# Hybrid transformer with two attention paths, MLP layers and mixture-of-experts blocks

A Trainium2 kernel in raw Bass, and a series of changes to it. Each change is traced through the code, then its result is given.

The tokens are held in SBUF as eight groups of 512 columns, in the buffers `X` and `A`, and seven phases of kinds A, M, F and B update them. The function `walk` gives the tensor, scalar, vector and GpSimd engines one common order of pieces: in each slot of a step, the main pieces of a group, then `post` stages of the group before, then `pre` stages of the group after. Each engine's `Counts` adds up the events of the pieces passed so far, and `c.wait` turns that count into a semaphore target, with a term in the loop index inside `Fori`. Every phase ends for a group with a vector-engine add into `X` or `A`, which increments `S["added"]`. The sync engine loads constants and weights and, in the last phase, stores each group of `X` once `S["added"]` has reached its target.

## The inputs

The reference program's inputs, by name, type and shape:

~~~text
L0_attn_a_x: float32 [16, 256, 128]
L0_attn_a_ln1_g: float32 [2, 128]
L0_attn_a_ln1_b: float32 [2, 128]
L0_attn_a_ln2_g: float32 [2, 128]
L0_attn_a_ln2_b: float32 [2, 128]
L0_attn_a_wq: float32 [2, 128, 128]
L0_attn_a_bq: float32 [2, 128]
L0_attn_a_wk: float32 [2, 128, 128]
L0_attn_a_bk: float32 [2, 128]
L0_attn_a_wv: float32 [2, 128, 128]
L0_attn_a_bv: float32 [2, 128]
L0_attn_a_wo: float32 [2, 128, 128]
L0_attn_a_w1: float32 [2, 128, 512]
L0_attn_a_b1: float32 [2, 512]
L0_attn_a_w2: float32 [2, 512, 128]
L0_attn_b_Wq: float32 [128, 128]
L0_attn_b_Wk: float32 [128, 128]
L0_attn_b_Wv: float32 [128, 128]
L0_attn_b_Wfc: float32 [128, 128]
L0_attn_b_bfc: float32 [128]
L0_attn_b_gamma: float32 [128]
L0_attn_b_beta: float32 [128]
L0_ffn_w12: float32 [8, 256, 128]
L0_ffn_w3: float32 [8, 128, 128]
L0_ffn_shared_w1: float32 [512, 128]
L0_ffn_shared_w2: float32 [512, 128]
L0_ffn_shared_w3: float32 [128, 512]
L0_ffn_router_w: float32 [8, 128]
L0_ffn_expert_bias: float32 [8]
~~~

## The kernel

This version passes the check below. Parts that the changes do not touch are left out, as marked.

~~~python
from contextlib import ExitStack
import numpy as np
import concourse.bass as bass
from concourse import mybir
F32 = mybir.dt.float32
F32R = mybir.dt.float32r
ACT = mybir.ActivationFunctionType
ALU = mybir.AluOpType
AX_X = mybir.AxisListType.X
P = 128
BATCH, SEQ, D = 16, 256, 128
LAYERS, HEADS, DH, ROT = 2, 2, 64, 32
HID_A = 512
EXPERTS, TOP_K, ROUTED_H, HID_S = 8, 2, 128, 512
GT = 512
GROUPS = BATCH * SEQ // GT
TILES = GT // P
EPS = 1e-5
SIG = 1.702
SCALE_B = 1.0 / float(np.sqrt(D))
MASKED = -3.0e38
W_LAYER = 4 * D + 2 * HID_A
W_Q, W_K, W_V, W_O, W_1, W_2 = 0, D, 2 * D, 3 * D, 4 * D, 4 * D + HID_A
W_B = LAYERS * W_LAYER
W_F = W_B + 4 * D
FTILES = HID_S // P + EXPERTS
SHARED = HID_S // P
W_R = W_F + FTILES * 3 * D
W_COLS = W_R + EXPERTS
V_GB = 4 * LAYERS
V_BIAS = V_GB + 2
BIASES = 7 * LAYERS + 1
V_COLS = V_BIAS + BIASES
C_ID, C_FK, C_FQ, C_MASK, C_TIE = 0, P, P + SEQ, P + 2 * SEQ, P + 3 * SEQ
C_COLS = C_TIE + EXPERTS * EXPERTS
SEL_R = EXPERTS * P
SEL_COLS = SEL_R + P
PHASES = [("A", 0), ("M", 0), ("A", 1), ("M", 1), ("F", 0), ("B", 0), ("F", 1)]
UNROLL = 2
MAIN = {
# ... lines 41 to 44 left out
def hidden_slots(n, shared):
    return [[("H" if t < shared else "R", t)] * (t < n) + [("X", t - 1)] * (1 <= t <= n)
            + [("Y", t - 2)] * (t >= 2) + [("G", t)] * (shared <= t < n) for t in range(n + 2)]
MAIN["M"] = hidden_slots(HID_A // P, HID_A // P)
MAIN["F"] = hidden_slots(FTILES, SHARED)
POST_SLOT = {
    ("A", "A"): [0, 0, 1, 2, 3, 4, 5, 6, 7, 8],
    ("A", "M"): [0, 0, 0, 1, 1, 1, 1, 1, 3, 3],
    ("B", "F"): [0, 0, 0, 0, 1, 1, 1, 1, 3, 3],
    ("B", "B"): [0, 0, 1, 1, 2, 2, 3, 4, 4, 5],
}
POST_LATE = [0, 0, 0, 0, 0, 0, 0, 0, 1, 1]
PRE_SLOT = {
    ("A", "A"): [0, 1, 2, 3, 4, 5, 6, 7, 8, 9, 10, 11, 11],
    ("A", "M"): [0, 1, 2, 3, 4],
    ("M", "M"): [0, 1, 2, 3, 4],
    ("M", "A"): [0, 1, 2, 3, 4, 5, 5, 5, 5, 5, 5, 5, 5],
    ("M", "F"): [0, 1, 2, 3, 4, 5, 5, 5, 5, 5, 5, 5],
    ("F", "F"): [1, 2, 3, 4, 5, 6, 6, 7, 8, 10, 11, 12],
    ("F", "B"): [1, 2, 3, 4, 5, 6, 7, 8, 9, 10, 11, 12, 13],
    ("B", "B"): [1, 2, 2, 3, 3, 4, 4, 4, 4, 5, 5, 5, 5],
    ("B", "F"): [1, 2, 2, 3, 3, 4, 4, 5, 5, 5, 5, 5],
}
POST_STAGES = 10
PRE_STAGES = {"A": 13, "M": 5, "F": 12, "B": 13}
_NORM = {0: dict(ln=1), 1: dict(ln=3, dev=1), 2: dict(xn=1), 3: dict(xT=1), 4: dict(xh=1, xl=1)}
_LAST = {7: dict(ysb=1), 8: dict(yT=1), 9: dict(added=1)}
EVENTS = {
    "A": {"S": dict(s=1, smax=1, p=1), "T": dict(pT=1, ph=1, pl=1), "V": dict(pv=1)},
    "B": {"S": dict(s=1, smax=4, p=1), "T": dict(pT=1, ph=1, pl=1), "V": dict(pv=1)},
    "M": {"H": dict(h=1, u=1), "X": dict(hh=1, hl=1), "Y": dict(y=1)},
    "F": {"H": dict(h=1, u=1, f=1), "R": dict(h=1, u=1, v1=1), "G": dict(gb=1, f=1),
          "X": dict(hh=1, hl=1), "Y": dict(y=1)},
}
POST_EVENTS = {
    "A": {0: dict(oc=1, rec=1, rpad=2), 1: dict(rT=1), 2: dict(rs=1), 3: dict(rb=1), 4: dict(of=1),
          5: dict(oh=1, ol=1), 6: dict(y=1), **_LAST},
    "M": _LAST,
    "F": _LAST,
    "B": {0: dict(oc=1, rec=1), 1: dict(oT=1), 2: dict(w=1, ln=1), 3: dict(ln=3, dev=1, wn=1),
          4: dict(wT=1), 5: dict(oh=1, ol=1), 6: dict(y=1), **_LAST},
}
PRE_EVENTS = {
    "A": {**_NORM, 5: dict(q=1), 6: dict(qf=1), 7: dict(qh=1, ql=1, k=1), 8: dict(kf=1),
          9: dict(kh=1, kl=1, v=1), 10: dict(vT=1), 11: dict(vt=1), 12: dict(vh=1, vl=1)},
    "M": _NORM,
    "F": {**_NORM, 5: dict(lg=1), 6: dict(z=3), 7: dict(zs=1), 8: dict(sc=2, dif=1),
          9: dict(gate=5), 10: dict(gT=1), 11: dict(gs=1)},
    "B": {**_NORM, 5: dict(q=1), 6: dict(qh=1, ql=1), 7: dict(k=1), 8: dict(kh=1, kl=1),
          9: dict(v=1), 10: dict(vT=1), 11: dict(vt=1), 12: dict(vtok=1, vh=1, vl=1)},
}
SEMS = sorted({n for t in (EVENTS, POST_EVENTS, PRE_EVENTS) for k in t.values() for e in k.values()
               for n in e})
def per_group(kind):
    total = dict.fromkeys(SEMS, 0)
    for events in ([EVENTS[kind][what] for slot in MAIN[kind] for what, _ in slot]
                   + [POST_EVENTS[kind].get(n, {}) for n in range(POST_STAGES)]
                   + [PRE_EVENTS[kind].get(n, {}) for n in range(PRE_STAGES[kind])]):
        for name, by in events.items():
            total[name] += by
    return total
class Counts:
    def __init__(self, eng, sems):
        self.eng, self.sems = eng, sems
        self.before = dict.fromkeys(SEMS, 0)
        self.turn, self.per = None, {}
    def wait(self, name, plus=0):
        n = self.before[name] + plus
        if self.turn is not None:
            self.eng.wait_ge(self.sems[name], self.turn * (UNROLL * self.per[name]) + n)
        elif n > 0:
            self.eng.wait_ge(self.sems[name], n)
    def passed(self, events):
        for name, by in events.items():
            self.before[name] += by
def walk(c, main, post, pre):
    def piece(fn, events, phase, g, what):
        fn(phase, g, what)
        c.passed(events)
    def step(ph, g, prev, nxt):
        kind = PHASES[ph][0]
        for slot, pieces in enumerate(MAIN[kind]):
            for what in pieces:
                piece(main, EVENTS[kind][what[0]], PHASES[ph], g, what)
            if prev:
                for stage, at in enumerate(POST_SLOT.get((prev[0], kind), POST_LATE)):
                    if at == slot:
                        piece(post, POST_EVENTS[prev[0]].get(stage, {}), prev, g - 1, stage)
            if nxt:
                for stage, at in enumerate(PRE_SLOT[(kind, nxt[0])]):
                    if at == slot:
                        piece(pre, PRE_EVENTS[nxt[0]].get(stage, {}), nxt, g + 1, stage)
    for stage in range(PRE_STAGES[PHASES[0][0]]):
        piece(pre, PRE_EVENTS[PHASES[0][0]].get(stage, {}), PHASES[0], Group(0), stage)
    for ph, me in enumerate(PHASES):
        step(ph, Group(0), PHASES[ph - 1] if ph else None, me)
        before = dict(c.before)
        turns = (GROUPS - 2) // UNROLL
        c.per = per_group(me[0])
        with c.eng.Fori(0, turns) as i:
            c.turn = i
            for j in range(UNROLL):
                step(ph, Group(1 + j, i), me, me)
            c.turn = None
        for name in SEMS:
            assert c.before[name] == before[name] + UNROLL * c.per[name]
            c.before[name] = before[name] + turns * UNROLL * c.per[name]
# ... lines 152 to 154 left out
class Group:
    def __init__(self, n, turn=None):
        self.n, self.turn = n, turn
    def __add__(self, k):
        if self.turn is None:
            return Group((self.n + k) % GROUPS)
        return Group(self.n + k, self.turn)
    def __sub__(self, k):
        return self + (-k)
    @property
    def odd(self):
        return self.n % 2
    def at(self, size):
        return self.n * size if self.turn is None else self.turn * (UNROLL * size) + self.n * size
def hybrid_kernel(nc, x, weights, vecs, ebias, consts, selectors, out):
    with ExitStack() as ctx:
        def sb(name, shape, dt=F32):
            return ctx.enter_context(nc.sbuf_tensor(name, shape, dt))
        def sem(name):
            return ctx.enter_context(nc.semaphore(name))
        psum = ctx.enter_context(nc.psum_tensor("psum", [P, 8, GT], F32))
# ... lines 176 to 182 left out
        X = sb("X", [P, GROUPS * GT])
        A = sb("A", [P, GROUPS * GT])
# ... lines 185 to 195 left out
        def work(n, k=1):
            return stage[:, n * GT:(n + k) * GT]
# ... lines 198 to 238 left out
        S = {name: sem("s_" + name) for name in SEMS}
        x_in = [sem(f"x_in{g}") for g in range(GROUPS)]
        w_in = [sem(f"w_in{n}") for n in range(4)]
        c_in, const_r, bias_mm, bias_sum, folded, w_hi, w_lo_dve, w_lo_pool, ln0, dev0, pt_zero, stored = (
            sem(n) for n in ("c_in", "const_r", "bias_mm", "bias_sum", "folded", "w_hi", "w_lo_dve",
                             "w_lo_pool", "ln0", "dev0", "pt_zero", "stored"))
        x_v = x.rearrange("b (t p) d -> p (b t) d", p=P)
        out_v = out.rearrange("b (t p) d -> p (b t) d", p=P)
        X3 = X[:, :].rearrange("p (t d) -> p t d", d=D)
        CHUNKS = [(0, W_LAYER), (W_LAYER, W_B), (W_B, W_F), (W_F, W_COLS)]
        BIAS_OF = []
        for l in range(LAYERS):
            BIAS_OF += [(l * W_LAYER + w, 4 * l + 1) for w in (W_Q, W_K, W_V)]
            BIAS_OF += [(l * W_LAYER + W_1 + n * P, 4 * l + 3) for n in range(HID_A // P)]
        BIAS_OF.append((W_B + 3 * D, V_GB + 1))
        def W(col, n=P):
            return wh[:, col:col + n], wl[:, col:col + n]
        def state(phase):
            return A if phase[0] in "AM" else X
        def tiles(ap):
            return ap.rearrange("p (t d) -> p t d", t=TILES)
        block = ctx.enter_context(nc.Block())
        @block.sync
        def _(sp):
            sp.dma_start(con[:, :], consts).then_inc(c_in, 16)
            sp.dma_start(A[0:2 * EXPERTS, 0:SEL_COLS], selectors).then_inc(c_in, 16)
            sp.dma_start(vec[:, :], vecs).then_inc(c_in, 16)
            sp.dma_start(eb[:, :], ebias.partition_broadcast(P)).then_inc(c_in, 16)
            for n, (a, b) in enumerate(CHUNKS):
                sp.dma_start(stage[:, a:b], weights[:, a:b]).then_inc(w_in[n], 16)
            before = (len(PHASES) - 1) * GROUPS
            with sp.Fori(0, GROUPS) as g:
                sp.wait_ge(S["added"], g + (before + 1))
                sp.dma_start(out_v[:, bass.ds(g * TILES, TILES), :],
                             X3[:, bass.ds(g * TILES, TILES), :]).then_inc(stored, 16)
            sp.wait_ge(stored, 16 * GROUPS)
        @block.tensor
        def _(eng):
            c = Counts(eng, S)
            mm, turn = nc.tensor.matmul, nc.tensor.transpose
            def product(to, w, hi, lo, start=True, stop=True):
                mm(to, w[0], hi, start=start, stop=False)
                mm(to, w[0], lo, start=False, stop=False)
                return mm(to, w[1], hi, start=False, stop=stop)
            def turn4(to, src):
                for t in range(TILES):
                    ins = turn(to[:, t * P:(t + 1) * P], src[:, t * P:(t + 1) * P], ident)
                return ins
            def turn4_r(to, src, m):
                for t in range(TILES):
                    ins = turn(to[0:m, t * P:(t + 1) * P].bitcast(F32R), src[:, t, :], id_r[:, :])
                return ins
            def free_t(kind):
                for name in ("xl", "added") + (("w", "ol") if kind == "B" else ()):
                    c.wait(name)
            eng.wait_ge(c_in, 64)
# ... lines 295 to 300 left out
            ins.then_inc(bias_mm, 1)
            eng.wait_ge(const_r, 4)
            eng.wait_ge(bias_sum, 1)
            eng.wait_ge(w_lo_dve, 3)
            eng.wait_ge(w_lo_pool, 1)
            def main(phase, g, piece):
# ... lines 307 to 370 left out
                if what == "Y":
                    if i == 0:
                        c.wait("ysb")
                    less = -1 if i < n_tiles - 1 else 0
                    c.wait("hh", less)
                    c.wait("hl", less)
                    col = (layer * W_LAYER + W_2 + i * P) if kind == "M" else W_F + (3 * i + 2) * D
                    product(bank_y, W(col), hh[:, i % 4], hl[:, i % 4], start=(i == 0),
                            stop=(i == n_tiles - 1)).then_inc(S["y"], 1)
            def post(phase, g, n):
                kind, layer = phase
                if kind == "A" and n == 1:
                    c.wait("rpad")
                    c.wait("vh")
                    c.wait("vl")
                    turn4_r(bank_j, rpad, 2 * HEADS).then_inc(S["rT"], 1)
                if kind == "A" and n == 3:
                    c.wait("rs")
                    mm(bank_j, sel_r[:, :], rs[:, :], start=True, stop=True).then_inc(S["rb"], 1)
                if kind == "B" and n == 1:
                    c.wait("oc")
                    free_t(kind)
                    turn4(bank_t, oc).then_inc(S["oT"], 1)
                if kind == "B" and n == 4:
                    c.wait("wn")
                    free_t(kind)
                    turn4(bank_t, wn).then_inc(S["wT"], 1)
                if kind in "AB" and n == 6:
                    c.wait("oh")
                    c.wait("ol")
                    c.wait("ysb")
                    col = layer * W_LAYER + W_O if kind == "A" else W_B + 3 * D
                    product(bank_y, W(col), oh[:, :], ol[:, :]).then_inc(S["y"], 1)
                if n == 8:
                    c.wait("ysb")
                    free_t(kind)
                    turn4(bank_t, ysb).then_inc(S["yT"], 1)
            def pre(phase, g, n):
                (kind, layer), p = phase, g.odd
# ... lines 410 to 442 left out
        def _(eng):
            c = Counts(eng, S)
            act = nc.scalar.activation
            for g in range(GROUPS):
                eng.dma_start(X3[:, TILES * g:TILES * (g + 1), :],
                              x_v[:, TILES * g:TILES * (g + 1), :]).then_inc(x_in[g], 16)
# ... lines 449 to 451 left out
                    eng.wait_ge(folded, n + 1)
                act(wh[:, a:b], stage[:, a:b], ACT.Copy).then_inc(w_hi, 1)
            eng.wait_ge(bias_sum, 3)
            def main(phase, g, piece):
                (kind, layer), (what, i), p = phase, piece, g.odd
                if what == "S":
                    b, h = (i // HEADS, i % HEADS) if kind == "A" else (i, 0)
                    c.wait("smax", EVENTS[kind]["S"]["smax"])
                    c.wait("pT")
                    for qt in range(2):
                        acc = sums[:, p, 2 * b + qt, h:h + 1]
                        if kind == "A":
                            cols = slice(qt * SEQ, (qt + 1) * SEQ)
                            ins = act(prob[i % 2][:, cols], bank_s[i % 2][:, cols], ACT.Exp,
                                      bias=nmax[:, i, qt:qt + 1], scale=1.0, accum_out=acc)
                        else:
                            cols = slice(0, P) if qt == 0 else slice(P, 3 * P)
                            ins = act(prob[i % 2][:, cols], sm[i % 2][:, cols], ACT.Exp,
                                      bias=nmax[:, i, qt:qt + 1], scale=1.0, accum_out=acc)
                    ins.then_inc(S["p"], 1)
                if what == "T":
                    c.wait("pT", 1)
                    c.wait("pv", -1)
                    if kind == "A":
                        act(hh[:, i % 2], bank_p[i % 2], ACT.Copy).then_inc(S["ph"], 1)
                    else:
                        act(hh[:, i % 2, P:], bank_p[i % 2][:, 0:3 * P], ACT.Copy).then_inc(S["ph"], 1)
                if what in "HR":
                    c.wait("h", 1)
                    if kind == "M":
                        c.wait("hl")
                        col = 7 * layer + 3 + i
                        act(f[i % 2], bank_h[i], ACT.Silu, bias=bias[:, col:col + 1],
                            scale=SIG).then_inc(S["u"], 1)
                    else:
                        act(u[i % 2], bank_h1[i % 2], ACT.Silu).then_inc(S["u"], 1)
                if what == "X":
                    if kind == "M":
                        c.wait("u", -1 if i + 1 < HID_A // P else 0)
                    else:
                        c.wait("f", -1 if i + 1 < SHARED else 0)
                    act(hh[:, i % 4], f[i % 2], ACT.Copy).then_inc(S["hh"], 1)
            def post(phase, g, n):
                kind, layer = phase
                if kind in "AB" and n == 0:
                    c.wait("pv")
                    c.wait("of" if kind == "A" else "oT")
                    act(oc, bank_o, ACT.Copy).then_inc(S["oc"], 1)
                if kind == "A" and n == 2:
                    c.wait("rT")
                    act(rs[:, :], bank_j[0:2 * HEADS, :], ACT.Copy).then_inc(S["rs"], 1)
                if kind == "A" and n == 5:
                    c.wait("of")
                    act(oh[:, :], of, ACT.Copy).then_inc(S["oh"], 1)
                if kind == "B" and n == 5:
                    c.wait("wT")
                    act(oh[:, :], bank_t, ACT.Copy).then_inc(S["oh"], 1)
                if n == 7:
                    c.wait("y")
                    c.wait("yT")
                    if kind == "B":
                        act(ysb, bank_y, ACT.Identity, bias=bias[:, BIASES - 1:BIASES],
                            scale=1.0).then_inc(S["ysb"], 1)
                    else:
                        act(ysb, bank_y, ACT.Copy).then_inc(S["ysb"], 1)
            def pre(phase, g, n):
                (kind, layer), p = phase, g.odd
# ... lines 519 to 527 left out
                if kind == "B" and n == 6:
                    c.wait("q")
                    act(qh[:, p], bank_j, ACT.Copy, scale=SCALE_B).then_inc(S["qh"], 1)
                if kind == "B" and n == 8:
                    c.wait("k")
                    act(kh[:, p], bank_j, ACT.Copy).then_inc(S["kh"], 1)
                if kind in "AB" and n == 10:
                    c.wait("v")
                    c.wait("vt")
                    if kind == "A":
                        act(vT, bank_j, ACT.Identity, bias=bias[:, 7 * layer + 2:7 * layer + 3],
                            scale=1.0).then_inc(S["vT"], 1)
                    else:
                        act(vT, bank_j, ACT.Copy).then_inc(S["vT"], 1)
                if kind == "A" and n == 12:
                    c.wait("vt")
                    act(vh[:, p, :, 0:4:3, :],
                        bank_j.rearrange("p (t h d) -> p t h d", t=TILES, h=HEADS),
                        ACT.Copy).then_inc(S["vh"], 1)
                if kind == "B" and n == 12:
                    c.wait("vt")
                    c.wait("w")
                    c.wait("hl")
                    act(vtok[p], bank_j, ACT.Copy).then_inc(S["vtok"], 1)
                    act(vh[:, p, :, 0:2, :],
                        bank_j.rearrange("p (t h d) -> p t h d", t=TILES, h=HEADS),
                        ACT.Copy).then_inc(S["vh"], 1)
                if kind == "F" and n == 7:
                    c.wait("z")
                    act(zs[:, :], zz[:, :], ACT.Silu).then_inc(S["zs"], 1)
                if kind == "F" and n == 11:
                    c.wait("gT")
                    act(gs[p][:, :], bank_j[0:2 * EXPERTS, :], ACT.Copy).then_inc(S["gs"], 1)
            walk(c, main, post, pre)
        @block.vector
        def _(eng):
            c = Counts(eng, S)
            v = nc.vector
            def stats(src, name_sem):
                for t in range(TILES):
                    ins = v.bn_stats(bst[:, t, :], src(t))
                return ins.then_inc(name_sem, 1)
            def moments(name_sem, wait):
                v.tensor_tensor(mo[:, :, 0], bst[:, :, 1], bst[:, :, 4], ALU.add)
                v.tensor_tensor(mo[:, :, 1], bst[:, :, 1], bst[:, :, 4], ALU.subtract)
                v.tensor_tensor(mo[:, :, 2], bst[:, :, 2], bst[:, :, 5], ALU.add).then_inc(name_sem, 1)
                wait(1)
                v.tensor_scalar(mean[:, :], mo[:, :, 0], 0.5, None, ALU.mult)
                v.scalar_tensor_tensor(out=mo[:, :, 3], in0=mo[:, :, 1], scalar=0.25, in1=mo[:, :, 1],
                                       op0=ALU.mult, op1=ALU.mult)
                v.tensor_scalar(mo[:, :, 4], mo[:, :, 2], 1.0 / D, EPS, ALU.mult,
                                ALU.add).then_inc(name_sem, 1)
                wait(2)
                v.tensor_tensor(vare[:, :], mo[:, :, 3], mo[:, :, 4], ALU.add).then_inc(name_sem, 1)
            def normalize(dst, src):
                for t in range(TILES):
                    ins = v.tensor_scalar(dst(t), src(t), mean[:, t:t + 1], rstd[:, t:t + 1],
                                          ALU.subtract, ALU.mult)
                return ins
            eng.wait_ge(c_in, 64)
            v.tensor_copy(id_r[:, :], ident).then_inc(const_r, 1)
            v.tensor_copy(sel_e[:, :, :].rearrange("k e m -> k (e m)"),
                          A[0:2 * EXPERTS, 0:SEL_R]).then_inc(const_r, 1)
            v.tensor_copy(sel_r[:, :], A[0:2 * HEADS, SEL_R:SEL_COLS]).then_inc(const_r, 1)
            eng.wait_ge(const_r, 4)
            for z in (vh, vl):
                v.memset(z[:, :, :, :, :].rearrange("p a t h d -> p (a t h d)").bitcast(F32), 0.0)
            for g in range(GROUPS):
                eng.wait_ge(x_in[g], 16)
                def tile(ap):
                    return lambda t: ap[:, g * GT + t * D:g * GT + (t + 1) * D]
# ... lines 599 to 607 left out
            for l in range(LAYERS):
                cols = bias[:, 7 * l + 3:7 * l + 7]
                v.tensor_scalar(cols, cols, SIG, None, ALU.mult).then_inc(bias_sum, 1)
            for l in range(LAYERS):
                for col, n, gcol in ((W_Q, 3 * D, 4 * l), (W_1, HID_A, 4 * l + 2)):
# ... lines 613 to 615 left out
            w = stage[:, W_B + 3 * D:W_F]
            v.tensor_scalar(w, w, vec[:, V_GB:V_GB + 1], None, ALU.mult).then_inc(folded, 1)
            for n, (a, b) in enumerate(CHUNKS[:3]):
                eng.wait_ge(w_hi, n + 1)
# ... lines 620 to 624 left out
            eng.wait_ge(bias_sum, 3)
            eng.wait_ge(ln0, 5 * GROUPS)
            def main(phase, g, piece):
                (kind, layer), (what, i), p = phase, piece, g.odd
                if what == "S":
                    if kind == "B" and i == 0 and g.turn is None and g.n == 0:
                        c.wait("y")
                        v.memset(hh[:, 0:2, 0:P].bitcast(F32), 0.0).then_inc(pt_zero, 1)
                        v.memset(hl[:, 0:2, 0:P].bitcast(F32), 0.0).then_inc(pt_zero, 1)
                    c.wait("s", 1)
                    if kind == "A":
                        v.tensor_reduce(nmax[:, i, :], bank_s[i % 2].rearrange("p (q k) -> p q k", q=2),
                                        AX_X, ALU.max, negate=True).then_inc(S["smax"], 1)
                    else:
# ... lines 639 to 644 left out
                        for qt, (dst, _, _) in enumerate(parts):
                            c.wait("smax", qt + 1)
                            v.tensor_reduce(nmax[:, i, qt:qt + 1], dst, AX_X, ALU.max,
                                            negate=True).then_inc(S["smax"], 1)
# ... lines 649 to 654 left out
                if kind == "F" and what == "H":
                    c.wait("u", 1)
                    c.wait("hl")
                    v.tensor_tensor(f[i % 2], u[i % 2], bank_h2[i % 2], ALU.mult).then_inc(S["f"], 1)
                if what == "R":
# ... lines 660 to 662 left out
                if what == "G":
                    c.wait("v1")
                    c.wait("gb", 1)
                    c.wait("hl", -1)
                    v.tensor_tensor(f[i % 2], v1[i % 2], bank_g, ALU.mult).then_inc(S["f"], 1)
            def post(phase, g, n):
                (kind, layer), p = phase, g.odd
                if kind in "AB" and n == 0:
                    c.wait("p")
                    heads = HEADS if kind == "A" else 1
                    v.reciprocal(rec[:, :, 0:heads], sums[:, p, :, 0:heads]).then_inc(S["rec"], 1)
                    if kind == "A":
                        c.wait("rec", 1)
                        c.wait("rT")
                        v.tensor_copy(rpad[:, :, 0:2], rec[:, :, :]).then_inc(S["rpad"], 1)
                        c.wait("rpad", 1)
                        v.tensor_tensor(rpad[:, :, 2:4], rec[:, :, :], rpad[:, :, 0:2].bitcast(F32),
                                        ALU.subtract).then_inc(S["rpad"], 1)
                if kind == "A" and n == 4:
                    c.wait("oc")
                    c.wait("rb")
                    c.wait("ol")
                    v.tensor_tensor(of, oc, bank_j, ALU.mult).then_inc(S["of"], 1)
                if kind == "B" and n == 2:
                    c.wait("oT")
                    c.wait("rec")
                    c.wait("vtok")
                    c.wait("wn")
                    for t in range(TILES):
                        cols = slice(t * P, (t + 1) * P)
                        ins = v.scalar_tensor_tensor(out=wsum[:, cols], in0=bank_t[:, cols],
                                                     scalar=rec[:, t, 0:1], in1=vtok[p][:, cols],
                                                     op0=ALU.mult, op1=ALU.add)
                    ins.then_inc(S["w"], 1)
                    c.wait("w", 1)
                    stats(lambda t: wsum[:, t * P:(t + 1) * P], S["ln"])
                if kind == "B" and n == 3:
                    c.wait("ln")
                    moments(S["ln"], lambda n: c.wait("ln", n))
                    c.wait("dev", 1)
                    c.wait("wT")
                    normalize(lambda t: wn[:, t * P:(t + 1) * P],
                              lambda t: wsum[:, t * P:(t + 1) * P]).then_inc(S["wn"], 1)
                if kind == "B" and n == 5:
                    c.wait("oh", 1)
                    v.tensor_tensor(ol[:, :], bank_t, oh[:, :].bitcast(F32),
                                    ALU.subtract).then_inc(S["ol"], 1)
                if n == 9:
                    c.wait("yT")
                    mine = state(phase)[:, bass.ds(g.at(GT), GT)]
                    if kind == "M":
                        ins = v.scalar_tensor_tensor(out=mine, in0=bank_t, scalar=1.0 / SIG, in1=mine,
                                                     op0=ALU.mult, op1=ALU.add)
                        if layer == LAYERS - 1:
                            ins.then_inc(ln0, 1)
                            last_add(g)
                        else:
                            ins.then_inc(S["added"], 1)
                    else:
                        v.tensor_tensor(mine, mine, bank_t, ALU.add).then_inc(S["added"], 1)
            def last_add(g):
                n = 5 * GROUPS + 1
                if g.turn is not None:
                    eng.wait_ge(ln0, g.turn * UNROLL + (n + g.n))
                else:
                    eng.wait_ge(ln0, n + g.n)
                xs, as_ = (z[:, bass.ds(g.at(GT), GT)] for z in (X, A))
                v.tensor_tensor(xs, xs, as_, ALU.add).then_inc(S["added"], 1)
            def pre(phase, g, n):
                (kind, layer), p = phase, g.odd
                src = lambda t: state(phase)[:, bass.ds(g.at(GT) + t * D, D)]
                if n == 0:
                    c.wait("added")
                    c.wait("xn")
                    stats(src, S["ln"])
# ... lines 738 to 814 left out
        def _(eng):
            c = Counts(eng, S)
            def rest(dst, whole, hi, sem_):
                nc.gpsimd.tensor_tensor(dst, whole, hi.bitcast(F32), ALU.subtract).then_inc(sem_, 1)
            def inverse_deviation(sem_):
                nc.gpsimd.tensor_tensor(rstd[:, :], vare[:, :], power[:, :], ALU.pow).then_inc(sem_, 1)
            nc.gpsimd.memset(power[:, :], -0.5).then_inc(const_r, 1)
            eng.wait_ge(const_r, 4)
            for g in range(GROUPS):
                eng.wait_ge(ln0, 5 * g + 4)
                inverse_deviation(dev0)
            a, b = CHUNKS[3]
            eng.wait_ge(w_hi, 4)
            rest(wl[:, a:b], stage[:, a:b], wh[:, a:b], w_lo_pool)
            def main(phase, g, piece):
                (kind, layer), (what, i) = phase, piece
                if what == "X":
                    c.wait("hh", 1)
                    rest(hl[:, i % 4], f[i % 2], hh[:, i % 4], S["hl"])
            def post(phase, g, n):
                if phase[0] == "B" and n == 3:
                    c.wait("ln", 3)
                    inverse_deviation(S["dev"])
                if phase[0] == "A" and n == 5:
                    c.wait("oh", 1)
                    rest(ol[:, :], of, oh[:, :], S["ol"])
            def pre(phase, g, n):
                (kind, layer), p = phase, g.odd
                if n == 1:
                    c.wait("ln", 3)
                    inverse_deviation(S["dev"])
                if kind == "A" and n == 7:
                    c.wait("qh", 1)
                    rest(ql[:, p], qf, qh[:, p], S["ql"])
                if kind == "A" and n == 9:
                    c.wait("kh", 1)
                    rest(kl[:, p], kf, kh[:, p], S["kl"])
                if kind == "B" and n == 12:
                    c.wait("vtok", 1)
                    c.wait("vh", 1)
                    rest(vl[:, p, :, 0:2, :], vtok[p].rearrange("p (t h d) -> p t h d", t=TILES, h=HEADS),
                         vh[:, p, :, 0:2, :], S["vl"])
                if kind == "F" and n == 8:
                    c.wait("sc", 2)
                    c.wait("gate")
                    te = [P, TILES, EXPERTS, EXPERTS]
                    nc.gpsimd.tensor_tensor(
                        dif[:, :, :].rearrange("p (t e) j -> p t e j", t=TILES),
                        scb[:, :, :].unsqueeze(2).broadcast_to(te),
                        scb[:, :, :].unsqueeze(3).broadcast_to(te), ALU.subtract).then_inc(S["dif"], 1)
            walk(c, main, post, pre)
def constants():
    con = np.zeros((P, C_COLS), np.float32)
    con[:, C_ID:C_ID + P] = np.eye(P)
    freqs = np.array([
        1.0, 1.1132636070251465, 1.2393558025360107, 1.3797296285629272, 1.5360027551651,
        1.7099759578704834, 1.9036539793014526, 2.1192686557769775, 2.359304666519165,
        2.626527786254883, 2.924017906188965, 3.255202531814575, 3.623898506164551,
        4.034354209899902, 4.491300106048584, 4.999999523162842], np.float32)
    rad = (np.arange(1, SEQ + 1, dtype=np.float32)[:, None] * freqs) * np.float32(np.pi)
    rad = np.tile(rad, (1, 2)).astype(np.float64)
    sign = np.where(np.arange(ROT) % 2 == 0, -1.0, 1.0)
    factor = np.ones((HEADS, DH, SEQ))
    factor[:, :ROT, :] = (np.sin(rad) + sign * np.cos(rad)).T[None]
    con[:, C_FK:C_FK + SEQ] = factor.reshape(P, SEQ)
    con[:, C_FQ:C_FQ + SEQ] = factor.reshape(P, SEQ) / np.sqrt(DH)
    con[:, C_MASK + P:C_MASK + 2 * P] = np.where(np.tri(P, dtype=bool), 0.0, MASKED)
    e, j = np.divmod(np.arange(EXPERTS * EXPERTS), EXPERTS)
    con[:, C_TIE:C_TIE + EXPERTS * EXPERTS] = np.where(j < e, -1e-37, 0.0)
    return con
def selection():
    sel = np.zeros((2 * EXPERTS, SEL_COLS), np.float32)
    for part in range(2):
        for k in range(EXPERTS):
            sel[part * EXPERTS + k, k * P:(k + 1) * P] = 1.0
        for k in range(HEADS):
            sel[part * HEADS + k, SEL_R + k * DH:SEL_R + (k + 1) * DH] = 1.0
    return sel
def kernel(**inputs):
    import concourse.bacc as bacc
    from concourse.bass_utils import run_bass_kernel_spmd
    i = {k: np.asarray(v) for k, v in inputs.items()}
    a, b, f = ({k[len(p):]: v for k, v in i.items() if k.startswith(p)}
               for p in ("L0_attn_a_", "L0_attn_b_", "L0_ffn_"))
    cols = []
    for l in range(LAYERS):
        cols += [a["wq"][l], a["wk"][l], a["wv"][l], a["wo"][l], a["w1"][l]]
        cols += [a["w2"][l][n * P:(n + 1) * P] for n in range(HID_A // P)]
    cols += [b["Wq"], b["Wk"], b["Wv"], b["Wfc"]]
    for n in range(SHARED):
        rows = slice(n * P, (n + 1) * P)
        cols += [f["shared_w1"][rows].T, f["shared_w2"][rows].T, f["shared_w3"][:, rows].T]
# ... lines 907 to 926 left out
    args = [nc.dram_tensor(k, v.shape, mybir.dt.from_np(v.dtype), kind="ExternalInput").ap()
            for k, v in arrays.items()]
    out = nc.dram_tensor("out", a["x"].shape, F32, kind="ExternalOutput").ap()
# ... lines 930 to 933 left out
~~~

## The check

Each version is built for the chip and then run in the instruction-level simulator with its race detector on. The run must end, and the outputs must be finite and agree with the reference within bounds. A version can fail by a data race (a PSUM bank conflict among them), a semaphore race, a deadlock, NaN or inf, wrong values, a read of memory that it has not written, or a refusal by the build. The simulator fills memory that was never written with NaN and refuses most reads of bytes that still belong to an earlier tile.

## Change 1, to the kernel above

~~~diff
--- before.py
+++ after.py
@@ -266,7 +266,7 @@
             sp.dma_start(eb[:, :], ebias.partition_broadcast(P)).then_inc(c_in, 16)
             for n, (a, b) in enumerate(CHUNKS):
                 sp.dma_start(stage[:, a:b], weights[:, a:b]).then_inc(w_in[n], 16)
-            before = (len(PHASES) - 1) * GROUPS
+            before = 1 + (len(PHASES) - 1) * GROUPS
             with sp.Fori(0, GROUPS) as g:
                 sp.wait_ge(S["added"], g + (before + 1))
                 sp.dma_start(out_v[:, bass.ds(g * TILES, TILES), :],
~~~

The change adds one to `before`, so each turn of the sync engine's store loop waits for a value of `S["added"]` that is one higher. Two things are to be checked: whether `S["added"]` reaches the value that the last turn of the loop waits for, and whether each wait that is met proves the last phase's add into the stored group of `X` complete.

`GROUPS` is 16 · 256 / 512 = 8 and `PHASES` has seven entries. `_LAST` books `9: dict(added=1)` once per group and phase. The vector engine gives that one in `post` at `n == 9`, or in `last_add` for the final M layer, whose first add goes to `ln0` instead. So `S["added"]` ends at 7 · 8 = 56. With `before = 1 + (len(PHASES) - 1) * GROUPS` = 49, turn g waits for g + 50. Turns 0 to 6 ask for 50 to 56, and turn 7 asks for 57.

The adds run on one engine in group order, and each increments on completion. A value of g + 50 holds 48 adds of the first six phases and g + 2 of the last, so each wait that is met proves group g complete.

The last add waits only for `yT`, runs, and leaves 56. No 57th add exists. The sync engine stays at `sp.wait_ge(S["added"], g + (before + 1))` with g = 7, never issues the DMA of group 7 and never reaches `sp.wait_ge(stored, 16 * GROUPS)`. The block cannot end.

Verdict: it deadlocks.

Result: the version deadlocked.

~~~text
DeadlockException: Deadlock detected!
simulate(): machine quiescent with 5 timeline(s) still parked — deadlock:
  The program has branches, so an instruction said to be still to come may never run.
  Core 0: SP is stuck at I-9942 (FusedRegOps, just before kernel.py:272): s_added (Sem100) is 56 and must be >= 57. Everything found on this core that adds to it has run; DVE I-9218 (TensorTensor, kernel.py:722) is the last in program order.
  Core 0: PE is stuck at I-9933 (EventSemaphore, just after kernel.py:285): barrier_Pool_Activation_PE_DVE_SP_release (Sem97) is 0 and must be >= 1. PL I-9940 (EventSemaphore) would add 4, but comes 1 instruction after I-9939, where PL is stuck.
[cut]
~~~

## Change 2, to the kernel above

~~~diff
--- before.py
+++ after.py
@@ -62,8 +62,8 @@
     ("M", "F"): [0, 1, 2, 3, 4, 5, 5, 5, 5, 5, 5, 5],
     ("F", "F"): [1, 2, 3, 4, 5, 6, 6, 7, 8, 10, 11, 12],
     ("F", "B"): [1, 2, 3, 4, 5, 6, 7, 8, 9, 10, 11, 12, 13],
-    ("B", "B"): [1, 2, 2, 3, 3, 4, 4, 4, 4, 5, 5, 5, 5],
-    ("B", "F"): [1, 2, 2, 3, 3, 4, 4, 5, 5, 5, 5, 5],
+    ("B", "B"): [0, 1, 2, 3, 3, 4, 4, 4, 4, 5, 5, 5, 5],
+    ("B", "F"): [0, 1, 2, 3, 3, 4, 4, 5, 5, 5, 5, 5],
 }
 POST_STAGES = 10
 PRE_STAGES = {"A": 13, "M": 5, "F": 12, "B": 13}
~~~

The change moves `pre` stages 0 and 1 one slot earlier in `PRE_SLOT` when a B group runs before a B or F group. Two things are to be checked: whether `bst` still holds the next group's statistics when `pre` stage 1 takes its moments, given `post` stages 2 and 3, and whether `state(phase)` for that group is final when stage 0 reads it.

In each slot `step` runs the main pieces, then `post` stages, then `pre` stages. Inside phase B, `POST_SLOT` for `("B", "B")` is `[0, 0, 1, 1, 2, 2, 3, 4, 4, 5]`, so `post` stages 2 and 3 stand in slot 1. With the change `pre` stage 0 is in slot 0 and stage 1 in slot 1. The vector engine's order becomes `stats(src, S["ln"])` for group g + 1, then `stats(lambda t: wsum[:, t * P:(t + 1) * P], S["ln"])` for group g - 1, then the moments of `post` stage 3, then those of `pre` stage 1. Both `stats` calls fill `bst[:, t, :]` for all four t, so the second erases the first.

`state(phase)` is `X` for B and F. The group that stage 0 reads got its preceding add in an earlier step, and `c.wait("added")` counts it, so the source is final.

Every engine counts `ln` in the same new order, so all waits are met. `mean` and `vare` for group g + 1 then describe `wsum` of group g - 1. The row `("B", "F")` meets the same `post` stages, so group 0 of the phase F after it also normalizes with foreign statistics.

Verdict: it gives wrong values.

Result: the version gave wrong values.

~~~text
output 0 (16, 256, 128): relative error 2.279e-01 (under 2e-2 is asked for); farthest at (0, 7, 64): -77.89691162109375 for 0.5118618011474609
~~~

## Change 3, to the kernel above

~~~diff
--- before.py
+++ after.py
@@ -95,6 +95,7 @@
 }
 SEMS = sorted({n for t in (EVENTS, POST_EVENTS, PRE_EVENTS) for k in t.values() for e in k.values()
                for n in e})
+SEEDED = ("added", "of", "oT", "ol", "rT", "w", "wT", "wn", "yT", "ysb")
 def per_group(kind):
     total = dict.fromkeys(SEMS, 0)
     for events in ([EVENTS[kind][what] for slot in MAIN[kind] for what, _ in slot]
@@ -106,11 +107,12 @@
 class Counts:
     def __init__(self, eng, sems):
         self.eng, self.sems = eng, sems
-        self.before = dict.fromkeys(SEMS, 0)
+        self.before = {name: int(name in SEEDED) for name in SEMS}
         self.turn, self.per = None, {}
     def wait(self, name, plus=0):
         n = self.before[name] + plus
-        if self.turn is not None:
+        if self.turn is not None and self.per[name]:
+            assert n > 0, (name, n)
             self.eng.wait_ge(self.sems[name], self.turn * (UNROLL * self.per[name]) + n)
         elif n > 0:
             self.eng.wait_ge(self.sems[name], n)
@@ -260,6 +262,8 @@
         block = ctx.enter_context(nc.Block())
         @block.sync
         def _(sp):
+            for name in SEEDED:
+                sp.sem_inc(S[name], 1)
             sp.dma_start(con[:, :], consts).then_inc(c_in, 16)
             sp.dma_start(A[0:2 * EXPERTS, 0:SEL_COLS], selectors).then_inc(c_in, 16)
             sp.dma_start(vec[:, :], vecs).then_inc(c_in, 16)
~~~

The change has the sync engine add one to each `SEEDED` semaphore, starts their counts in `Counts` at one, and gives loop waits on semaphores with zero `per` a constant target. Two things are to be checked: whether those constant targets still cover the events they guard, and whether the store loop's target on `S["added"]` proves group `g` of `X` final before its DMA.

Inside `Fori` the target was `self.turn * (UNROLL * self.per[name]) + n`. Where `per[name]` is 0 the product is 0 on every turn, so the constant n is the same number as before. The assertion `c.before[name] == before[name] + UNROLL * c.per[name]` confirms that no event of that name falls inside the loop. The constant targets therefore cover the same events.

Each `SEEDED` semaphore now holds one more than its events, and `Counts` starts at one to match. The store loop does not use `Counts`. It still has `before = (len(PHASES) - 1) * GROUPS` = 48, so turn g waits for `S["added"]` ≥ g + 49, which the seed and 48 + g adds satisfy.

For g = 0 those 48 adds are the first six phases. The last phase's add into group 0 is the 49th. The store may thus read columns 0 to 511 of `X` while `v.tensor_tensor(mine, mine, bank_t, ALU.add)` writes them, since that add waits only for `yT` and never for `stored`. Nothing orders the two, and stale or mixed data can be stored.

Verdict: it fails with a data race.

Result: the version failed with a data race.

~~~text
RaceCondition: Single-core race (core 0)
WRITE(X) without proper synchronization with prior op READ(X) that updates stored to 16, but this WRITE only waited on stored >= 0. The prior op is SDMA packets on HWDGE queue of SP (qSPDynamicHW) engines 0,1,2,3,4,5,6,7,8,9,10,11,12,13,14,15 (#8 on engine 0).
Prior Instruction I-90 :  SP DMACopy out=[dt.float32@out_set:R[SP_tmp_82][[128, 128], [16384, 4], [1, 128]], R64[SP_bcreg1_lo:SP_bcreg1_hi]] in=[dt.float32@X_set:R[SP_tmp_88][[4096, 128], [128, 4], [1, 128]], R64[SP_bcreg1_lo:SP_bcreg1_hi]] queue=qSPDynamicHW mode=Copy oob_is_err=True cce_op=AluOpType.bypass single_packet=False ant_dge_precooked=True  update:S[stored]+=16
[cut]
~~~

## Change 4, to the kernel above

~~~diff
--- before.py
+++ after.py
@@ -95,6 +95,7 @@
 }
 SEMS = sorted({n for t in (EVENTS, POST_EVENTS, PRE_EVENTS) for k in t.values() for e in k.values()
                for n in e})
+SEEDED = ("added", "of", "oT", "ol", "rT", "w", "wT", "wn", "yT", "ysb")
 def per_group(kind):
     total = dict.fromkeys(SEMS, 0)
     for events in ([EVENTS[kind][what] for slot in MAIN[kind] for what, _ in slot]
@@ -106,11 +107,12 @@
 class Counts:
     def __init__(self, eng, sems):
         self.eng, self.sems = eng, sems
-        self.before = dict.fromkeys(SEMS, 0)
+        self.before = {name: int(name in SEEDED) for name in SEMS}
         self.turn, self.per = None, {}
     def wait(self, name, plus=0):
         n = self.before[name] + plus
-        if self.turn is not None:
+        if self.turn is not None and self.per[name]:
+            assert n > 0, (name, n)
             self.eng.wait_ge(self.sems[name], self.turn * (UNROLL * self.per[name]) + n)
         elif n > 0:
             self.eng.wait_ge(self.sems[name], n)
@@ -260,13 +262,15 @@
         block = ctx.enter_context(nc.Block())
         @block.sync
         def _(sp):
+            for name in SEEDED:
+                sp.sem_inc(S[name], 1)
             sp.dma_start(con[:, :], consts).then_inc(c_in, 16)
             sp.dma_start(A[0:2 * EXPERTS, 0:SEL_COLS], selectors).then_inc(c_in, 16)
             sp.dma_start(vec[:, :], vecs).then_inc(c_in, 16)
             sp.dma_start(eb[:, :], ebias.partition_broadcast(P)).then_inc(c_in, 16)
             for n, (a, b) in enumerate(CHUNKS):
                 sp.dma_start(stage[:, a:b], weights[:, a:b]).then_inc(w_in[n], 16)
-            before = (len(PHASES) - 1) * GROUPS
+            before = 1 + (len(PHASES) - 1) * GROUPS
             with sp.Fori(0, GROUPS) as g:
                 sp.wait_ge(S["added"], g + (before + 1))
                 sp.dma_start(out_v[:, bass.ds(g * TILES, TILES), :],
~~~

The change seeds each `SEEDED` semaphore with one, starts its count in `Counts` at one, makes loop waits constant where `per` is zero, and raises the store loop's `before` by one. Two things are to be checked: whether every wait on a seeded semaphore, the store loop's included, counts the seed exactly once, and whether the constant waits still cover the events they guard.

`sp.sem_inc(S[name], 1)` runs once per name in `SEEDED`, ahead of the sync engine's DMAs and waits, so no seed depends on another engine. `Counts` starts those names at 1, `passed` adds only real events, and the loop's closing line adds `turns * UNROLL * c.per[name]` to a value already holding that 1. Each `c.wait` target thus contains the seed once, and a semaphore at 1 + k proves k events.

The store loop adds its own one: `before` is 1 + 6 · 8 = 49 and turn g waits for g + 50. That value means 49 + g adds, which are 48 from the first six phases and those of groups 0 to g in the last, in vector-engine order. The top value is 1 + 7 · 8 = 57, and turn 7 asks for 7 + 50 = 57, so every turn is released.

Where `per[name]` is 0, the former term `self.turn * (UNROLL * self.per[name])` was 0 on every turn. The target n already counts every earlier event of that name, and none occurs inside the loop, so the constant wait covers what it covered. A loop wait ahead of its name's first event, such as the scalar engine's `c.wait("of" if kind == "A" else "oT")` in `post` stage 0 of the first A phase, now has the seed in its target, so `assert n > 0` holds there.

Verdict: it passes the check.

Result: the version passed the check.

## Change 5, to the kernel above

~~~diff
--- before.py
+++ after.py
@@ -866,11 +866,7 @@
 def constants():
     con = np.zeros((P, C_COLS), np.float32)
     con[:, C_ID:C_ID + P] = np.eye(P)
-    freqs = np.array([
-        1.0, 1.1132636070251465, 1.2393558025360107, 1.3797296285629272, 1.5360027551651,
-        1.7099759578704834, 1.9036539793014526, 2.1192686557769775, 2.359304666519165,
-        2.626527786254883, 2.924017906188965, 3.255202531814575, 3.623898506164551,
-        4.034354209899902, 4.491300106048584, 4.999999523162842], np.float32)
+    freqs = np.float32(2.0) ** np.linspace(0.0, np.log2(5.0), ROT // 2).astype(np.float32)
     rad = (np.arange(1, SEQ + 1, dtype=np.float32)[:, None] * freqs) * np.float32(np.pi)
     rad = np.tile(rad, (1, 2)).astype(np.float64)
     sign = np.where(np.arange(ROT) % 2 == 0, -1.0, 1.0)
~~~

The change computes `freqs` in `constants` as float32 powers of two over a `linspace`, in place of sixteen literal values. Two things are to be checked: whether the computed values stay close enough to the reference's frequencies after `rad` scales them by positions up to `SEQ` and by pi, and whether the array has the length and dtype that `rad` and `factor[:, :ROT, :]` need.

`np.linspace(0.0, np.log2(5.0), ROT // 2)` runs from 0 to 2.3219 in 16 points, so the powers are 5^(k/15): 1.0, 1.11326, 1.23936 and on to 5, the printed series. Rounding the top exponent to float32 lowers it by about 7e-8, which puts the power 2.4e-7 below 5; the literal 4.999999523162842 is the float32 step below 5. Rounding of exponent and power keeps each entry within about two float32 steps of its literal, at most 1e-6 near 5. Times 256 positions and pi, the phase in `rad` moves by about 8e-4 of some 4021 radians, and the float32 rounding of the two products can bring that to about 1.4e-3. The sum of sine and cosine moves by at most 1.414 times that, about 2e-3, and that much only at the highest frequencies and last positions.

`ROT // 2` is 16, so `rad` is 256 × 16, and `np.tile(rad, (1, 2))` makes 256 × 32. Transposed it fills `factor[:, :ROT, :]`, 32 × 256 per head. A float32 scalar raised to a float32 array is float32, as the literal array was. Only the contents of two constant tables change, and no wait or buffer does.

Verdict: it passes the check.

Result: the version passed the check.
